# Rebalancing the per-batch step of the attention and expert pipeline: layernorm application, key splitting, Vector-engine order and up-projection order

A Trainium2 kernel in raw Bass, reviewed for correctness before it was run.

## The reference

~~~python
import numpy as np
import jax
import jax.numpy as jnp
def _softmax(x, axis=-1):
    return jax.nn.softmax(x, axis=axis)
def _gelu(x):
    return jax.nn.gelu(x, approximate=True)
def _silu(x):
    return jax.nn.silu(x)
def _sigmoid(x):
    return jax.nn.sigmoid(x)
def _layernorm(x, axis=-1, eps=1e-05):
    m = jnp.mean(x, axis=axis, keepdims=True)
    v = jnp.var(x, axis=axis, keepdims=True)
    return (x - m) / jnp.sqrt(v + eps)
def _scatter_add(tgt, idx, src, axis=0):
    return tgt.at[idx].add(src)
def _segment_sum(src, seg, n):
    return jax.ops.segment_sum(src, seg, n)
kernel_name = 'mk_xattn_ffn_d1_seqx_r4_cc21e9'
def setup_inputs(seed: int=0):
    np.random.seed(seed)
    _w = jnp.asarray
    def _rec_inputs():
        import jax
        import jax.numpy as jnp
        _rk = jax.random.key(seed)
        x = 7.22e-05 + 1 * jax.random.normal(jax.random.fold_in(_rk, 1), (32, 128, 1024), jnp.float32)
        _lenS = 128 - jax.random.randint(jax.random.fold_in(_rk, 7), (32,), 0, max(1, 128 // 4) + 1, jnp.int32)
        _lenS2 = 128 - jax.random.randint(jax.random.fold_in(_rk, 8), (32,), 0, max(1, 128 // 4) + 1, jnp.int32)
        _ctx_4096P = jax.random.normal(jax.random.fold_in(_rk, 11), (32, 16, 1024), jnp.float32)
        _ctx_4096c = jax.random.dirichlet(jax.random.fold_in(_rk, 511), 0.3 * jnp.ones((16,), jnp.float32), (32, 128))
        _ctx_4096t = jnp.einsum('bsk,bkd->bsd', _ctx_4096c, _ctx_4096P)
        _ctx_4096t = _ctx_4096t * jax.lax.rsqrt(jnp.mean(jnp.square(_ctx_4096t)) + 1e-12) * 0.953939
        ctx_4096 = 4.13588e-05 + 0.999923 * (_ctx_4096t + 0.3 * jax.random.normal(jax.random.fold_in(_rk, 611), (32, 128, 1024), jnp.float32))
        return (x, ctx_4096)
    x, ctx_4096 = _rec_inputs()
    def _L0_xattn_setup():
        import jax, jax.numpy as jnp
        import numpy as np
        HEADS = 8
        WINDOW = 16
        def _pointwise(W, b, t):
            return jnp.einsum('oc,bct->bot', W, t) + b[None, :, None]
        key = jax.random.key(seed)
        ks = jax.random.split(key, 10)
        B, C, T = (4, 128, 1024)
        s = 0.02
        return {'x': jax.random.normal(ks[0], (B, C, T), jnp.float32), 'cond': jax.random.normal(ks[1], (B, C, T), jnp.float32), 'Wq': jax.random.normal(ks[2], (C, C), jnp.float32) * s, 'bq': jnp.zeros((C,), jnp.float32), 'Wk': jax.random.normal(ks[3], (C, C), jnp.float32) * s, 'bk': jnp.zeros((C,), jnp.float32), 'Wv': jax.random.normal(ks[4], (C, C), jnp.float32) * s, 'bv': jnp.zeros((C,), jnp.float32), 'Wo': jax.random.normal(ks[5], (C, C), jnp.float32) * s, 'bo': jnp.zeros((C,), jnp.float32)}
    _L0_xattn_all = _L0_xattn_setup()
    _L0_xattn_in = {k: v for k, v in _L0_xattn_all.items() if k in ('Wq', 'bq', 'Wk', 'bk', 'Wv', 'bv', 'Wo', 'bo')}
    del _L0_xattn_all
    def _L0_ffn_setup():
        import jax, jax.numpy as jnp
        import numpy as np
        N_EXPERTS = 8
        TOP_K = 2
        D_MODEL = 1024
        RANK = 64
        key = jax.random.key(seed)
        k0, k1, k2, k3 = jax.random.split(key, 4)
        inputs = jax.random.normal(k0, (4, 512, D_MODEL), dtype=jnp.float32)
        gate_w = jax.random.normal(k1, (N_EXPERTS, D_MODEL), dtype=jnp.float32) * 0.02
        lora_A = jax.random.normal(k2, (N_EXPERTS, RANK, D_MODEL), dtype=jnp.float32) * 0.02
        lora_B = jax.random.normal(k3, (N_EXPERTS, D_MODEL, RANK), dtype=jnp.float32) * 0.02
        return {'inputs': inputs, 'gate_w': gate_w, 'lora_A': lora_A, 'lora_B': lora_B}
    _L0_ffn_all = _L0_ffn_setup()
    _L0_ffn_in = {k: v for k, v in _L0_ffn_all.items() if k in ('gate_w', 'lora_A', 'lora_B')}
    del _L0_ffn_all
    return {'x': x, 'ctx_4096': ctx_4096, 'L0_xattn_Wq': _L0_xattn_in['Wq'], 'L0_xattn_bq': _L0_xattn_in['bq'], 'L0_xattn_Wk': _L0_xattn_in['Wk'], 'L0_xattn_bk': _L0_xattn_in['bk'], 'L0_xattn_Wv': _L0_xattn_in['Wv'], 'L0_xattn_bv': _L0_xattn_in['bv'], 'L0_xattn_Wo': _L0_xattn_in['Wo'], 'L0_xattn_bo': _L0_xattn_in['bo'], 'L0_ffn_gate_w': _L0_ffn_in['gate_w'], 'L0_ffn_lora_A': _L0_ffn_in['lora_A'], 'L0_ffn_lora_B': _L0_ffn_in['lora_B']}
def reference(x, ctx_4096, L0_xattn_Wq, L0_xattn_bq, L0_xattn_Wk, L0_xattn_bk, L0_xattn_Wv, L0_xattn_bv, L0_xattn_Wo, L0_xattn_bo, L0_ffn_gate_w, L0_ffn_lora_A, L0_ffn_lora_B):
    import jax
    import jax.numpy as jnp
    def _L0_xattn_ref(x, cond, Wq, bq, Wk, bk, Wv, bv, Wo, bo):
        import jax, jax.numpy as jnp
        import numpy as np
        HEADS = 8
        WINDOW = 16
        def _pointwise(W, b, t):
            return jnp.einsum('oc,bct->bot', W, t) + b[None, :, None]
        B, C, T = x.shape
        H, W = (HEADS, WINDOW)
        hd = C // H
        scale = hd ** (-0.5)
        pad_left = W // 2
        pad_right = W - pad_left - 1
        q = _pointwise(Wq, bq, x)
        k = _pointwise(Wk, bk, cond)
        v = _pointwise(Wv, bv, cond)
        k = jnp.pad(k, ((0, 0), (0, 0), (pad_left, pad_right)))
        v = jnp.pad(v, ((0, 0), (0, 0), (pad_left, pad_right)))
        idx = jnp.arange(T)[:, None] + jnp.arange(W)[None, :]
        k_win = k[:, :, idx].reshape(B, H, hd, T, W)
        v_win = v[:, :, idx].reshape(B, H, hd, T, W)
        qh = q.reshape(B, H, hd, T)
        dots = jnp.einsum('bhdt,bhdtw->bhtw', qh, k_win) * scale
        attn = jax.nn.softmax(dots, axis=-1)
        out = jnp.einsum('bhtw,bhdtw->bhdt', attn, v_win)
        out = out.reshape(B, C, T)
        return _pointwise(Wo, bo, out)
    def _L0_ffn_ref(inputs, gate_w, lora_A, lora_B):
        import jax, jax.numpy as jnp
        import numpy as np
        N_EXPERTS = 8
        TOP_K = 2
        D_MODEL = 1024
        RANK = 64
        x = inputs.reshape(-1, inputs.shape[-1])
        T = x.shape[0]
        gate_probs = jax.nn.softmax(x @ gate_w.T, axis=-1)
        weights, sel = jax.lax.top_k(gate_probs, TOP_K)
        weights = weights / jnp.sum(weights, axis=-1, keepdims=True)
        w_full = jnp.zeros((T, N_EXPERTS), dtype=x.dtype).at[jnp.arange(T)[:, None], sel].add(weights)
        out = jnp.zeros((T, D_MODEL), dtype=x.dtype)
        for e in range(N_EXPERTS):
            y = x @ lora_A[e].T @ lora_B[e].T
            out = out + w_full[:, e:e + 1] * y
        return out.reshape(inputs.shape[:-1] + (D_MODEL,))
    x = x + _L0_xattn_ref(_layernorm(x, axis=-1), ctx_4096, L0_xattn_Wq, L0_xattn_bq, L0_xattn_Wk, L0_xattn_bk, L0_xattn_Wv, L0_xattn_bv, L0_xattn_Wo, L0_xattn_bo)
    x = x + _L0_ffn_ref(_layernorm(x, axis=-1), L0_ffn_gate_w, L0_ffn_lora_A, L0_ffn_lora_B)
    return x
_drawn_inputs = setup_inputs
def setup_inputs(seed=0):
    import zlib
    import numpy as np
    out = dict(_drawn_inputs(seed))
    spreads = {'L0_xattn_bq': (0.0, 0.8),
     'L0_xattn_bk': (0.0, 0.8),
     'L0_xattn_bv': (0.0, 0.356),
     'L0_xattn_bo': (0.0, 0.1)}
    factors = {'ctx_4096': 4.123, 'L0_xattn_Wq': 8.0, 'L0_xattn_Wk': 8.0, 'L0_xattn_Wv': 4.117}
    for name, (base, spread) in spreads.items():
        noise = np.random.default_rng([zlib.crc32(name.encode()), seed]).standard_normal(out[name].shape)
        drawn = base * np.exp(spread * noise) if base else spread * noise
        out[name] = jnp.asarray(drawn.astype(out[name].dtype))
    for name, factor in factors.items():
        out[name] = (out[name] * factor).astype(out[name].dtype)
    return out
~~~

## The kernel before

This version passed the check below.

Parts that the change does not touch are left out, as marked.

~~~python
from contextlib import ExitStack
import numpy as np
import concourse.bass as bass
from concourse import mybir
F32 = mybir.dt.float32
F32R = mybir.dt.float32r
BF16 = mybir.dt.bfloat16
U32 = mybir.dt.uint32
ALU = mybir.AluOpType
ACT = mybir.ActivationFunctionType
AX_X = mybir.AxisListType.X
P = 128
T = 1024
BATCHES = 32
HEADS = 8
HD = P // HEADS
WINDOW = 16
PAD_LEFT = WINDOW // 2
QT = 16
KT = 32
TILES = T // QT
CHUNKS = 4
CT = TILES // CHUNKS
CW = CT * KT
HT = TILES // 2
GROUPS = 4
KPAD = T + 2 * PAD_LEFT
PAIRS = 4
PW = P // PAIRS
EXPERTS = 8
RANK = 64
ER = EXPERTS * RANK
FK = T // P
EK = ER // P
HALF = T // 2
ER2 = ER // 2
DW = ER + EXPERTS
D1 = ER2 + EXPERTS
EPS = 1e-5
SCALE = HD ** -0.5
MASKED = -1e30
class Batch:
# ... lines 43 to 50 left out
    @property
    def parity(self):
        return self.c % 2
    def row(self, eng):
        return self.c if isinstance(self.j, int) and self.j == 0 else eng.snap(self.j * 2 + self.c)
def build(nc, x, ctx, wqkvo, biases, down_w, up_w, ident_in, masks_in, consts_in, out):
    with ExitStack() as stack:
        def sb(name, shape, dt=F32):
            return stack.enter_context(nc.sbuf_tensor(name, shape, dt))
        def psum(name, cols):
            return stack.enter_context(nc.psum_tensor(name, [P, cols], F32))
        def sem(name):
            return stack.enter_context(nc.semaphore(name))
# ... lines 64 to 109 left out
        bank_c = psum("bank_c", T)
        small_in = sem("small_in")
        weights_in = [sem(f"weights_in{n}") for n in range(5)]
        weights_hi, weights_lo = sem("weights_hi"), sem("weights_lo")
        masks_ready, bq_ready = sem("masks_ready"), sem("bq_ready")
        pads_zero = sem("pads_zero")
        q_diag_zero, v_diag_zero = sem("q_diag_zero"), sem("v_diag_zero")
        raw_in = sem("raw_in")
        resid_in = [sem("resid_in0"), sem("resid_in1")]
        stored = [sem("stored0"), sem("stored1")]
        q_placed, v_placed = sem("q_placed"), sem("v_placed")
        q_done, k_done, v_done = sem("q_done"), sem("k_done"), sem("v_done")
        down_done, pv_done, ht_done = sem("down_done"), sem("pv_done"), sem("ht_done")
        scores_done, o_done = sem("scores_done"), sem("o_done")
        up_done, xt_done = sem("up_done"), sem("xt_done")
        q_out, k_out, v_out = sem("q_out"), sem("k_out"), sem("v_out")
        q_part1, q_part2, k_part1, k_part2 = sem("q_part1"), sem("q_part2"), sem("k_part1"), sem("k_part2")
        gap_exp, even_out, ht_hi = sem("gap_exp"), sem("even_out"), sem("ht_hi")
        exp_done, xt_hi = sem("exp_done"), sem("xt_hi")
        v_t_done, gate_step, h_done = sem("v_t_done"), sem("gate_step"), sem("h_done")
        attn_done, attn_hi = sem("attn_done"), sem("attn_hi")
        ln1_step, xn_done, xn_hi = sem("ln1_step"), sem("xn_done"), sem("xn_hi")
        ht_lo, max_done, shifted = sem("ht_lo"), sem("max_done"), sem("shifted")
        sum_done, inv_done, prob_t_done = sem("sum_done"), sem("inv_done"), sem("prob_t_done")
        x1_done, ln2_step, xn2_done = sem("x1_done"), sem("ln2_step"), sem("xn2_done")
        ctx_hi, result_done, xt_lo = sem("ctx_hi"), sem("result_done"), sem("xt_lo")
        k_rest, k_part3 = sem("k_rest"), sem("k_part3")
        q_rest, q_part3 = sem("q_rest"), sem("q_part3")
        attn_lo, rstd1, xn_lo = sem("attn_lo"), sem("rstd1"), sem("xn_lo")
        prob_done, rstd2, ctx_lo = sem("prob_done"), sem("rstd2"), sem("ctx_lo")
        def piece(source, buffer, parts, lo, hi):
            return source[:, lo:hi], buffer[:, 0:hi - lo], parts[:, :, lo:hi]
        pieces = (piece(wqkvo, attn, w_split, 0, 4 * P),
                  piece(down_w, prob_t, down_split, 0, 3 * DW),
                  piece(down_w, resid_pair, down_split, 3 * DW, 6 * DW),
                  piece(up_w, v_diag, up_split, 0, EK * T),
                  piece(down_w, resid_pair, down_split, 6 * DW, FK * DW))
        block = stack.enter_context(nc.Block())
        def steps(eng, step):
            first, tail = 3, 5
# ... lines 150 to 160 left out
        def _(sp):
# ... lines 162 to 176 left out
            def constants():
                load_piece(0)
                sp.dma_start(consts[:], consts_in).then_inc(small_in, 16)
                sp.dma_start(bias[:], biases).then_inc(small_in, 16)
                sp.dma_start(prob[:, 0:P + CW], masks_in).then_inc(small_in, 16)
                sp.dma_start(ident[:], ident_in).then_inc(small_in, 16)
            def step(later, ahead, cur, prev, old):
                later_row, ahead_row, prev_row, old_row = (b and b.row(sp) for b in (later, ahead, prev, old))
                if prev:
                    if prev.c >= 2:
                        sp.wait_ge(stored[prev.parity], prev.turn(0))
                    if prev.c <= 1:
                        sp.wait_ge(weights_lo, 5)
                    sp.dma_start(resid[prev.parity], x[prev_row]).then_inc(resid_in[prev.parity], 16)
                if cur:
                    sp.wait_ge(scores_done, cur.count(CHUNKS, 2))
                    place_q(1)
                if ahead:
                    sp.wait_ge(xn_lo, ahead.count(1, 1))
                    sp.dma_start(raw[:], ctx[ahead_row]).then_inc(raw_in, 16)
                    if ahead.c == 0:
                        load_piece(1)
# ... lines 199 to 210 left out
                if later:
                    if later.c >= 1:
                        sp.wait_ge(ctx_lo, later.count(1, 0))
                    sp.dma_start(raw[:], x[later_row]).then_inc(raw_in, 16)
                    if later.c == 0:
                        constants()
                if ahead:
                    if ahead.c >= 1:
                        sp.wait_ge(scores_done, ahead.count(CHUNKS, 0))
                    else:
                        sp.wait_ge(q_diag_zero, 1)
                    sp.wait_ge(q_part3, ahead.count(1, 1))
                    place_q(0)
                if cur:
# ... lines 225 to 227 left out
                if old:
                    sp.wait_ge(result_done, old.count(2, 2))
                    sp.dma_start(out[old_row], resid[old.parity]).then_inc(stored[old.parity], 16)
            steps(sp, step)
            sp.wait_ge(stored[0], 16 * (BATCHES // 2))
            sp.wait_ge(stored[1], 16 * (BATCHES // 2))
        @block.tensor
        def _(pe):
# ... lines 236 to 281 left out
            def down(n, f):
# ... lines 283 to 286 left out
                if f == FK - 1:
                    last.then_inc(down_done, 1)
            def up(n, e):
                last = product(bank_a[:, n * HALF:(n + 1) * HALF], ht_split,
                               slice(e * P, (e + 1) * P), up_split,
# ... lines 292 to 295 left out
            def step(later, ahead, cur, prev, old):
                if cur:
# ... lines 298 to 303 left out
                    last.then_inc(v_done, 1)
                    pe.wait_ge(k_part3, cur.count(1, 1))
                    pe.wait_ge(q_placed, cur.count(32 * HEADS, 16 * HEADS))
                for m in range(2):
                    if m == 1 and old:
                        pe.wait_ge(xn2_done, old.count(1, 1))
                        if old.c >= 1:
                            pe.wait_ge(result_done, old.count(2, 0))
                        transposes(bank_a, xn2, range(0, 4)).then_inc(xt_done, 1)
                        transposes(bank_a, xn2, range(4, FK)).then_inc(xt_done, 1)
                    if cur:
                        open_scores(cur, m)
# ... lines 316 to 356 left out
                                pe.wait_ge(ctx_hi, ahead.count(1, 1))
                                pe.wait_ge(ctx_lo, ahead.count(1, 1))
                                pe.wait_ge(q_out, ahead.count(1, 1))
                            for n in ((0, 1), (2,), (3, 4), (5,))[s]:
                                last = project_pass(n, bank_c, 1, src_split)
                            if s == GROUPS - 1:
                                last.then_inc(k_done, 1)
                        if m == 3 and s == 2 and old:
                            pe.wait_ge(h_done, old.count(2, 2))
                            transposes(bank_a, h_sb, range(EK)).then_inc(ht_done, 1)
                if cur:
                    pe.wait_ge(v_placed, cur.count(32 * PAIRS, 16 * PAIRS))
                if old:
                    pe.wait_ge(ht_hi, old.count(1, 1))
                    pe.wait_ge(ht_lo, old.count(1, 1))
                for m in range(2):
                    if cur:
                        pe.wait_ge(prob_t_done, cur.count(CHUNKS, m + 1))
                        if cur.c >= 1:
                            pe.wait_ge(attn_done, cur.count(CHUNKS, m - 1))
                    for s in range(GROUPS):
                        if cur:
                            weighted_group(m, s)
                        if old:
                            up(m, s)
                        if m == 0 and prev:
                            if s == 0:
                                pe.wait_ge(attn_hi, prev.count(1, 1))
                                pe.wait_ge(attn_lo, prev.count(1, 1))
                                if ahead:
                                    pe.wait_ge(k_out, ahead.count(1, 1))
                                elif cur:
                                    pe.wait_ge(v_out, cur.count(1, 1))
                            for n in ((0, 1), (2,), (3, 4), (5,))[s]:
                                last = project_pass(n, bank_c, 3, attn_split)
                                if n % 3 == 2:
                                    last.then_inc(o_done, 1)
            steps(pe, step)
        @block.scalar
        def _(act):
            def split_hi(n):
                _, exact, parts = pieces[n]
                act.wait_ge(weights_in[n], 16)
                nc.scalar.activation(parts[:, 0, :], exact, ACT.Copy).then_inc(weights_hi, 1)
            split_hi(0)
            act.wait_ge(small_in, 16 * 4)
            nc.scalar.activation(mask_rows[:], prob[:, 0:P], ACT.Copy).then_inc(masks_ready, 1)
            nc.scalar.activation(mask_cols[:], prob[:, P:P + CW], ACT.Copy).then_inc(masks_ready, 1)
            nc.scalar.activation(bq_scaled[:], bias[:, 0:1], ACT.Copy, scale=SCALE).then_inc(bq_ready, 1)
            def even_heads(b, m):
                act.wait_ge(pv_done, b.count(CHUNKS, m + 1))
                if m == 0 and b.c >= 1:
                    act.wait_ge(attn_lo, b.count(1, 0))
                src = bank_b[2 + m % 2][:].rearrange("p (n h i) -> p n h i", h=2, i=QT)
                dst = attn[:, m * CT * QT:(m + 1) * CT * QT]
                nc.scalar.activation(dst.rearrange("p (n i) -> p n i", i=QT), src[:, :, 0, :],
                                     ACT.Copy, scale=consts[:, 0:1]).then_inc(even_out, 1)
            def exponentials(cur, m):
                act.wait_ge(shifted, cur.count(CHUNKS, m + 1))
                half = slice(m % 2 * CW, (m % 2 + 1) * CW)
                nc.scalar.activation(prob[:, half], prob[:, half], ACT.Exp).then_inc(exp_done, 1)
            def step(later, ahead, cur, prev, old):
                if old:
                    for n in range(2):
                        act.wait_ge(xt_done, old.count(2, n + 1))
                        if n == 0 and old.c >= 1:
                            act.wait_ge(down_done, old.count(2, 0))
                        half = slice(n * HALF, (n + 1) * HALF)
                        nc.scalar.activation(xt_split[:, 0, half], bank_a[:, half],
                                             ACT.Copy).then_inc(xt_hi, 1)
                if cur:
                    act.wait_ge(v_done, cur.count(1, 1))
                    if cur.c >= 1:
                        act.wait_ge(v_t_done, cur.count(CHUNKS, 0))
                    nc.scalar.activation(v_sb[:, PAD_LEFT:PAD_LEFT + T], bank_c[:], ACT.Identity,
                                         bias=bias[:, 2:3]).then_inc(v_out, 1)
                    if cur.c == 0:
                        split_hi(1)
# ... lines 435 to 438 left out
                if ahead:
                    act.wait_ge(q_done, ahead.count(1, 1))
                    if ahead.c >= 1:
                        act.wait_ge(q_part3, ahead.count(1, 0))
                    else:
                        act.wait_ge(bq_ready, 1)
                    nc.scalar.activation(q_sb[:].rearrange("p (h i n) -> p h n i", h=2, n=HT),
                                         bank_c[:].rearrange("p (h n i) -> p h n i", h=2, i=QT),
                                         ACT.Identity, bias=bq_scaled[:], scale=SCALE).then_inc(q_out, 1)
                    act.wait_ge(q_out, ahead.count(1, 1))
                    if ahead.c >= 1:
                        act.wait_ge(q_placed, ahead.count(32 * HEADS, 0))
                    nc.scalar.activation(q_parts[:, 0, :], q_sb[:], ACT.Copy).then_inc(q_part1, 1)
                if prev:
# ... lines 453 to 455 left out
                if old:
                    act.wait_ge(gate_step, old.count(13, 7))
                    nc.scalar.activation(gate[:, 1:2], gate[:, 0:1], ACT.Exp).then_inc(gap_exp, 1)
                if ahead:
                    act.wait_ge(q_rest, ahead.count(1, 1))
                    nc.scalar.activation(q_parts[:, 1, :], q_sb[:], ACT.Copy).then_inc(q_part2, 1)
                if cur:
                    exponentials(cur, 2)
                if old:
                    act.wait_ge(ht_done, old.count(1, 1))
                    if old.c >= 1:
                        act.wait_ge(up_done, old.count(2, 0))
                    nc.scalar.activation(ht_split[:, 0, :], bank_a[:, 0:ER], ACT.Copy).then_inc(ht_hi, 1)
                if ahead:
                    act.wait_ge(k_done, ahead.count(1, 1))
                    if ahead.c >= 1:
                        act.wait_ge(k_part3, ahead.count(1, 0))
                    nc.scalar.activation(k_sb[:], bank_c[:], ACT.Identity,
                                         bias=bias[:, 1:2]).then_inc(k_out, 1)
                    act.wait_ge(k_out, ahead.count(1, 1))
                    if ahead.c >= 1:
                        act.wait_ge(scores_done, ahead.count(CHUNKS, 0))
                    nc.scalar.activation(k_parts[:, 0, PAD_LEFT:PAD_LEFT + T], k_sb[:],
                                         ACT.Copy).then_inc(k_part1, 1)
                if cur:
                    exponentials(cur, 3)
                    even_heads(cur, 0)
                if ahead:
                    act.wait_ge(k_rest, ahead.count(1, 1))
                    nc.scalar.activation(k_parts[:, 1, PAD_LEFT:PAD_LEFT + T], k_sb[:],
                                         ACT.Copy).then_inc(k_part2, 1)
                if cur:
                    even_heads(cur, 1)
                    if cur.c == 0:
                        split_hi(4)
            steps(act, step)
        @block.vector
        def _(dve):
            def split_lo(n):
                _, exact, parts = pieces[n]
                dve.wait_ge(weights_hi, n + 1)
                nc.vector.tensor_tensor(parts[:, 1, :], exact, parts[:, 0, :].bitcast(F32),
                                        ALU.subtract).then_inc(weights_lo, 1)
            split_lo(0)
            dve.wait_ge(small_in, 16 * 4)
            def fence(semaphore, which):
                nc.vector.memset(fences[:, which:which + 1], 0.0).then_inc(semaphore, 1)
            def layernorm_stats(which, source, semaphore, batch):
                for n in range(2):
                    nc.vector.bn_stats(stats[:, which, n, :],
                                       source[:, n * HALF:(n + 1) * HALF]).then_inc(semaphore, 1)
                dve.wait_ge(semaphore, batch.count(6, 2))
                fence(semaphore, which)
                nc.vector.bn_aggr(moments[:, which, :],
                                  stats[:, which, :, :].rearrange("p a b -> p (a b)")).then_inc(semaphore, 1)
                dve.wait_ge(semaphore, batch.count(6, 4))
                nc.vector.tensor_scalar(var_eps[:, which:which + 1], moments[:, which, 1:2], EPS, None,
                                        ALU.add).then_inc(semaphore, 1)
            def layernorm_shift(which, semaphore, batch):
                nc.vector.scalar_tensor_tensor(shift[:, which:which + 1], moments[:, which, 0:1], -1.0,
                                               rstd[:, which:which + 1], ALU.mult,
                                               ALU.mult).then_inc(semaphore, 1)
                dve.wait_ge(semaphore, batch.count(6, 6))
            def join_heads(prev, m):
                dve.wait_ge(even_out, prev.count(CHUNKS, m + 1))
                src = bank_b[2 + m % 2][:].rearrange("p (n h i) -> p n h i", h=2, i=QT)
                dst = attn[:, m * CT * QT:(m + 1) * CT * QT].rearrange("p (n i) -> p n i", i=QT)
                nc.vector.scalar_tensor_tensor(dst, src[:, :, 1, :], consts[:, 1:2], dst,
                                               ALU.mult, ALU.add).then_inc(attn_done, 1)
            def choose_experts(old):
                dve.wait_ge(down_done, old.count(2, 1))
                nc.vector.tensor_copy(logits[:], bank_a[:, ER2:D1]).then_inc(gate_step, 1)
                dve.wait_ge(gate_step, old.count(13, 1))
                fence(gate_step, 2)
                nc.vector.max(top[:], logits[:]).then_inc(gate_step, 1)
# ... lines 531 to 535 left out
                nc.vector.tensor_tensor(gate[:, 0:1], top[:, 1:2], top[:, 0:1],
                                        ALU.subtract).then_inc(gate_step, 1)
                dve.wait_ge(gap_exp, old.count(1, 1))
                nc.vector.tensor_scalar(gate[:, 2:3], gate[:, 1:2], 1.0, None, ALU.add).then_inc(gate_step, 1)
                dve.wait_ge(gate_step, old.count(13, 8))
                nc.vector.reciprocal(gate[:, 3:4], gate[:, 2:3]).then_inc(gate_step, 1)
                dve.wait_ge(gate_step, old.count(13, 9))
                nc.vector.tensor_tensor(gate[:, 4:5], gate[:, 1:2], gate[:, 3:4], ALU.mult).then_inc(gate_step, 1)
                dve.wait_ge(gate_step, old.count(13, 10))
                for n in range(2):
                    nc.vector.tensor_scalar(pick[:, n, :], consts[:, 4:4 + EXPERTS],
                                            top_atf[:, n:n + 1], gate[:, 3 + n:4 + n],
                                            ALU.is_equal, ALU.mult).then_inc(gate_step, 1)
                dve.wait_ge(gate_step, old.count(13, 12))
                nc.vector.tensor_tensor(pick[:, 2, :], pick[:, 0, :], pick[:, 1, :],
                                        ALU.add).then_inc(gate_step, 1)
                dve.wait_ge(gate_step, old.count(13, 13))
            def weigh_experts(old, n):
# ... lines 554 to 557 left out
                nc.vector.tensor_tensor(
                    h_sb[:, n * ER2:(n + 1) * ER2].rearrange("p (e r) -> p e r", r=RANK),
                    bank_a[:, n * HALF:n * HALF + ER2].rearrange("p (e r) -> p e r", r=RANK),
                    pick[:, 2, experts].unsqueeze(2).broadcast_to([P, EXPERTS // 2, RANK]),
                    ALU.mult).then_inc(h_done, 1)
            def scores_shift(cur, m):
                cols = slice(m * CT, (m + 1) * CT)
                scores = bank_b[m % 2][:].rearrange("p (n j) -> p n j", j=KT)
# ... lines 566 to 570 left out
                nc.vector.tensor_tensor(prob[:, m % 2 * CW:(m % 2 + 1) * CW].rearrange("p (n j) -> p n j", j=KT), scores,
                                        row_max[:, cols].unsqueeze(2).broadcast_to([P, CT, KT]),
                                        ALU.subtract).then_inc(shifted, 1)
            def weights_sum(cur, m):
                cols = slice(m * CT, (m + 1) * CT)
                dve.wait_ge(exp_done, cur.count(CHUNKS, m + 1))
                nc.vector.tensor_reduce(row_sum[:, cols],
                                        prob[:, m % 2 * CW:(m % 2 + 1) * CW].rearrange("p (n j) -> p n j", j=KT),
                                        AX_X, ALU.add).then_inc(sum_done, 1)
                dve.wait_ge(sum_done, cur.count(CHUNKS, m + 1))
                if m == 0 and cur.c >= 1:
                    dve.wait_ge(prob_done, cur.count(CHUNKS, 0))
                nc.vector.reciprocal(row_inv[:, cols], row_sum[:, cols]).then_inc(inv_done, 1)
            def weights_transpose(cur, m):
                dve.wait_ge(prob_done, cur.count(CHUNKS, m + 1))
                if cur.c >= 1:
# ... lines 587 to 589 left out
            def add_mixture(old, n):
                y = resid[old.parity][:, n * HALF:(n + 1) * HALF]
                dve.wait_ge(up_done, old.count(2, n + 1))
                nc.vector.tensor_tensor(y, bank_a[:, n * HALF:(n + 1) * HALF], y,
                                        ALU.add).then_inc(result_done, 1)
            def step(later, ahead, cur, prev, old):
                if ahead:
                    dve.wait_ge(xn_done, ahead.count(1, 1))
                    if cur:
                        dve.wait_ge(v_done, cur.count(1, 1))
                    nc.vector.tensor_copy(src_split[:, 0, :], raw[:]).then_inc(xn_hi, 1)
                if old:
                    for n in range(2):
                        half = slice(n * HALF, (n + 1) * HALF)
                        dve.wait_ge(xt_hi, old.count(2, n + 1))
                        nc.vector.tensor_tensor(xt_split[:, 1, half], bank_a[:, half],
                                                xt_split[:, 0, half].bitcast(F32),
                                                ALU.subtract).then_inc(xt_lo, 1)
                if cur:
                    scores_shift(cur, 0)
                if cur:
                    for h in range(2):
                        dve.wait_ge(v_out, cur.count(1, 1))
                        if cur.c >= 1:
                            dve.wait_ge(v_placed, cur.count(32 * PAIRS, 16 * PAIRS * (h - 1)))
                        windows = bass.AP(tensor=v_sb[:].tensor, offset=h * HT * QT,
                                          ap=[[KPAD, P], [QT, HT], [1, KT]])
                        nc.vector.transpose(v_t[:, h, :].rearrange("p (c n) -> p n c", n=HT),
                                            windows).then_inc(v_t_done, 2)
                    if cur.c == 0:
                        split_lo(1)
                        split_lo(2)
                        split_lo(3)
                    weights_sum(cur, 0)
                    scores_shift(cur, 1)
                if prev:
                    join_heads(prev, 2)
                if cur:
                    weights_transpose(cur, 0)
                    weights_sum(cur, 1)
                if ahead:
                    dve.wait_ge(raw_in, ahead.count(32, 32))
                    dve.wait_ge(q_done, ahead.count(1, 1))
                    nc.vector.tensor_copy(src_split[:, 0, :], raw[:]).then_inc(ctx_hi, 1)
                if prev:
                    join_heads(prev, 3)
                    dve.wait_ge(attn_done, prev.count(CHUNKS, CHUNKS))
                    if prev.c >= 1:
                        dve.wait_ge(o_done, prev.count(2, 0))
                    nc.vector.tensor_copy(attn_split[:, 0, :], attn[:]).then_inc(attn_hi, 1)
                if old:
                    choose_experts(old)
                    weigh_experts(old, 0)
                if cur:
                    weights_transpose(cur, 1)
                if old:
                    weigh_experts(old, 1)
                if cur:
                    scores_shift(cur, 2)
                    weights_sum(cur, 2)
                if old:
                    dve.wait_ge(ht_hi, old.count(1, 1))
                    nc.vector.tensor_tensor(ht_split[:, 1, :], bank_a[:, 0:ER],
                                            ht_split[:, 0, :].bitcast(F32),
                                            ALU.subtract).then_inc(ht_lo, 1)
                if ahead:
                    dve.wait_ge(k_part1, ahead.count(1, 1))
                    nc.vector.tensor_tensor(k_sb[:], k_sb[:],
                                            k_parts[:, 0, PAD_LEFT:PAD_LEFT + T],
                                            ALU.subtract).then_inc(k_rest, 1)
                if cur:
                    scores_shift(cur, 3)
                if prev:
                    x1 = resid[prev.parity]
                    dve.wait_ge(resid_in[prev.parity], prev.turn(1))
                    for n in range(2):
                        half = slice(n * HALF, (n + 1) * HALF)
                        dve.wait_ge(o_done, prev.count(2, n + 1))
                        nc.vector.scalar_tensor_tensor(x1[:, half], bank_c[:, half], bias[:, 3:4],
                                                       x1[:, half], ALU.add,
                                                       ALU.add).then_inc(x1_done, 1)
                    dve.wait_ge(x1_done, prev.count(2, 2))
                    layernorm_stats(1, x1, ln2_step, prev)
                if later:
                    dve.wait_ge(raw_in, later.count(32, 16))
                    layernorm_stats(0, raw, ln1_step, later)
                if cur:
                    weights_transpose(cur, 2)
                    weights_sum(cur, 3)
                if ahead:
                    k_part = k_parts[:, :, PAD_LEFT:PAD_LEFT + T]
                    dve.wait_ge(k_part2, ahead.count(1, 1))
                    nc.vector.tensor_tensor(k_part[:, 2, :], k_sb[:], k_part[:, 1, :],
                                            ALU.subtract).then_inc(k_part3, 1)
                if cur:
                    join_heads(cur, 0)
                if prev:
                    dve.wait_ge(rstd2, prev.count(1, 1))
                    layernorm_shift(1, ln2_step, prev)
                    if prev.c >= 1:
                        dve.wait_ge(xt_done, prev.count(2, 0))
                    nc.vector.tensor_scalar(xn2[:], x1[:], rstd[:, 1:2], shift[:, 1:2], ALU.mult,
                                            ALU.add).then_inc(xn2_done, 1)
                if later:
                    dve.wait_ge(rstd1, later.count(1, 1))
                    layernorm_shift(0, ln1_step, later)
                    nc.vector.tensor_scalar(raw[:], raw[:], rstd[:, 0:1], shift[:, 0:1], ALU.mult,
                                            ALU.add).then_inc(xn_done, 1)
                if old:
                    add_mixture(old, 0)
                if cur:
                    weights_transpose(cur, 3)
                    join_heads(cur, 1)
                if old:
                    add_mixture(old, 1)
                if cur and cur.c == 0:
                    split_lo(4)
            steps(dve, step)
        @block.gpsimd
        def _(pool):
            for padded in (k_parts[:], v_sb[:].unsqueeze(1)):
                nc.gpsimd.memset(padded[:, :, 0:PAD_LEFT], 0.0).then_inc(pads_zero, 1)
                nc.gpsimd.memset(padded[:, :, PAD_LEFT + T:KPAD], 0.0).then_inc(pads_zero, 1)
            nc.gpsimd.memset(q_diag[:], 0.0).then_inc(q_diag_zero, 1)
            pool.wait_ge(small_in, 16 * 4)
            def weights_norm(cur, m):
                cols = slice(m * CT, (m + 1) * CT)
                pool.wait_ge(inv_done, cur.count(CHUNKS, m + 1))
                p3 = prob[:, m % 2 * CW:(m % 2 + 1) * CW].rearrange("p (n j) -> p n j", j=KT)
                nc.gpsimd.tensor_tensor(p3, p3, row_inv[:, cols].unsqueeze(2).broadcast_to([P, CT, KT]),
                                        ALU.mult).then_inc(prob_done, 1)
            def step(later, ahead, cur, prev, old):
                if ahead:
                    pool.wait_ge(xn_hi, ahead.count(1, 1))
                    nc.gpsimd.tensor_tensor(src_split[:, 1, :], raw[:], src_split[:, 0, :].bitcast(F32),
                                            ALU.subtract).then_inc(xn_lo, 1)
                if cur:
                    if cur.c == 0:
                        pool.wait_ge(weights_lo, 4)
                        nc.gpsimd.memset(v_diag[:], 0.0).then_inc(v_diag_zero, 1)
                    weights_norm(cur, 0)
                    weights_norm(cur, 1)
                if ahead:
                    pool.wait_ge(q_part1, ahead.count(1, 1))
                    nc.gpsimd.tensor_tensor(q_sb[:], q_sb[:], q_parts[:, 0, :],
                                            ALU.subtract).then_inc(q_rest, 1)
                    pool.wait_ge(ctx_hi, ahead.count(1, 1))
                    nc.gpsimd.tensor_tensor(src_split[:, 1, :], raw[:], src_split[:, 0, :].bitcast(F32),
                                            ALU.subtract).then_inc(ctx_lo, 1)
                if prev:
                    pool.wait_ge(attn_hi, prev.count(1, 1))
                    nc.gpsimd.tensor_tensor(attn_split[:, 1, :], attn[:], attn_split[:, 0, :].bitcast(F32),
                                            ALU.subtract).then_inc(attn_lo, 1)
                if ahead:
                    pool.wait_ge(q_part2, ahead.count(1, 1))
                    nc.gpsimd.tensor_tensor(q_parts[:, 2, :], q_sb[:], q_parts[:, 1, :],
                                            ALU.subtract).then_inc(q_part3, 1)
                if cur:
                    weights_norm(cur, 2)
                if prev:
                    pool.wait_ge(ln2_step, prev.count(6, 5))
                    nc.gpsimd.tensor_tensor(rstd[:, 1:2], var_eps[:, 1:2], consts[:, 2:3],
                                            ALU.pow).then_inc(rstd2, 1)
                if later:
                    pool.wait_ge(ln1_step, later.count(6, 5))
                    nc.gpsimd.tensor_tensor(rstd[:, 0:1], var_eps[:, 0:1], consts[:, 2:3],
                                            ALU.pow).then_inc(rstd1, 1)
                if cur:
                    weights_norm(cur, 3)
            steps(pool, step)
def shape_constants():
    rows = np.arange(P)
    mask_rows = (rows[:, None] == rows[None, :] % QT).astype(np.float32)
    key = np.arange(CW) % KT
    inside = (key[None, :] >= rows[:, None]) & (key[None, :] < rows[:, None] + WINDOW)
    mask_cols = np.where(inside | (rows[:, None] >= QT), 0.0, MASKED).astype(np.float32)
    consts = np.zeros((P, 4 + EXPERTS), np.float32)
    consts[:, 0] = rows // HD % 2 == 0
    consts[:, 1] = rows // HD % 2 == 1
    consts[:, 2] = -0.5
# ... lines 770 to 772 left out
def kernel(**inputs):
# ... lines 774 to 783 left out
    down = down.T.reshape(FK, P, DW).transpose(1, 0, 2).reshape(P, FK * DW)
    up = a["L0_ffn_lora_B"].transpose(0, 2, 1).reshape(EK, P, T).transpose(1, 0, 2).reshape(P, EK * T)
    ident, masks, consts = shape_constants()
    arrays = {
# ... lines 788 to 792 left out
    args = [nc.dram_tensor(k, v.shape, mybir.dt.from_np(v.dtype), kind="ExternalInput").ap()
            for k, v in arrays.items()]
    out = nc.dram_tensor("out", x.shape, mybir.dt.float32, kind="ExternalOutput").ap()
# ... lines 796 to 799 left out
~~~

## The change

The change takes load off the Vector engine in each pipeline step. Both layernorm applications move to the Scalar engine as `ACT.Identity` with per-partition scale and bias, and the two subtractions that split the keys move to GpSimd. On the Vector engine the first softmax chunks now run ahead of the two value transposes, so the weights of chunk 0 reach the matmuls sooner. On the Tensor engine the expert up-projection is issued after the output projection of the same group, and its `ht_hi`/`ht_lo` waits move down to the first use.

~~~diff
--- before.py
+++ after.py
@@ -132,10 +132,9 @@
         ht_lo, max_done, shifted = sem("ht_lo"), sem("max_done"), sem("shifted")
         sum_done, inv_done, prob_t_done = sem("sum_done"), sem("inv_done"), sem("prob_t_done")
         x1_done, ln2_step, xn2_done = sem("x1_done"), sem("ln2_step"), sem("xn2_done")
         ctx_hi, result_done, xt_lo = sem("ctx_hi"), sem("result_done"), sem("xt_lo")
-        k_rest, k_part3 = sem("k_rest"), sem("k_part3")
-        q_rest, q_part3 = sem("q_rest"), sem("q_part3")
+        q_rest, q_part3, k_rest, k_part3 = sem("q_rest"), sem("q_part3"), sem("k_rest"), sem("k_part3")
         attn_lo, rstd1, xn_lo = sem("attn_lo"), sem("rstd1"), sem("xn_lo")
         prob_done, rstd2, ctx_lo = sem("prob_done"), sem("rstd2"), sem("ctx_lo")
         def piece(source, buffer, parts, lo, hi):
             return source[:, lo:hi], buffer[:, 0:hi - lo], parts[:, :, lo:hi]
@@ -365,21 +364,16 @@
                             pe.wait_ge(h_done, old.count(2, 2))
                             transposes(bank_a, h_sb, range(EK)).then_inc(ht_done, 1)
                 if cur:
                     pe.wait_ge(v_placed, cur.count(32 * PAIRS, 16 * PAIRS))
-                if old:
-                    pe.wait_ge(ht_hi, old.count(1, 1))
-                    pe.wait_ge(ht_lo, old.count(1, 1))
                 for m in range(2):
                     if cur:
                         pe.wait_ge(prob_t_done, cur.count(CHUNKS, m + 1))
                         if cur.c >= 1:
                             pe.wait_ge(attn_done, cur.count(CHUNKS, m - 1))
                     for s in range(GROUPS):
                         if cur:
                             weighted_group(m, s)
-                        if old:
-                            up(m, s)
                         if m == 0 and prev:
                             if s == 0:
                                 pe.wait_ge(attn_hi, prev.count(1, 1))
                                 pe.wait_ge(attn_lo, prev.count(1, 1))
@@ -390,8 +384,13 @@
                             for n in ((0, 1), (2,), (3, 4), (5,))[s]:
                                 last = project_pass(n, bank_c, 3, attn_split)
                                 if n % 3 == 2:
                                     last.then_inc(o_done, 1)
+                        if old:
+                            if m == s == 0:
+                                pe.wait_ge(ht_hi, old.count(1, 1))
+                                pe.wait_ge(ht_lo, old.count(1, 1))
+                            up(m, s)
             steps(pe, step)
         @block.scalar
         def _(act):
             def split_hi(n):
@@ -479,8 +478,18 @@
                                          ACT.Copy).then_inc(k_part1, 1)
                 if cur:
                     exponentials(cur, 3)
                     even_heads(cur, 0)
+                if prev:
+                    act.wait_ge(ln2_step, prev.count(6, 6))
+                    if prev.c >= 1:
+                        act.wait_ge(xt_done, prev.count(2, 0))
+                    nc.scalar.activation(xn2[:], resid[prev.parity], ACT.Identity, bias=shift[:, 1:2],
+                                         scale=rstd[:, 1:2]).then_inc(xn2_done, 1)
+                if later:
+                    act.wait_ge(ln1_step, later.count(6, 6))
+                    nc.scalar.activation(raw[:], raw[:], ACT.Identity, bias=shift[:, 0:1],
+                                         scale=rstd[:, 0:1]).then_inc(xn_done, 1)
                 if ahead:
                     act.wait_ge(k_rest, ahead.count(1, 1))
                     nc.scalar.activation(k_parts[:, 1, PAD_LEFT:PAD_LEFT + T], k_sb[:],
                                          ACT.Copy).then_inc(k_part2, 1)
@@ -514,9 +523,8 @@
             def layernorm_shift(which, semaphore, batch):
                 nc.vector.scalar_tensor_tensor(shift[:, which:which + 1], moments[:, which, 0:1], -1.0,
                                                rstd[:, which:which + 1], ALU.mult,
                                                ALU.mult).then_inc(semaphore, 1)
-                dve.wait_ge(semaphore, batch.count(6, 6))
             def join_heads(prev, m):
                 dve.wait_ge(even_out, prev.count(CHUNKS, m + 1))
                 src = bank_b[2 + m % 2][:].rearrange("p (n h i) -> p n h i", h=2, i=QT)
                 dst = attn[:, m * CT * QT:(m + 1) * CT * QT].rearrange("p (n i) -> p n i", i=QT)
@@ -607,8 +615,15 @@
                                                 ALU.subtract).then_inc(xt_lo, 1)
                 if cur:
                     scores_shift(cur, 0)
                 if cur:
+                    weights_sum(cur, 0)
+                    scores_shift(cur, 1)
+                if prev:
+                    join_heads(prev, 2)
+                if cur:
+                    weights_transpose(cur, 0)
+                    weights_sum(cur, 1)
                     for h in range(2):
                         dve.wait_ge(v_out, cur.count(1, 1))
                         if cur.c >= 1:
                             dve.wait_ge(v_placed, cur.count(32 * PAIRS, 16 * PAIRS * (h - 1)))
@@ -619,15 +634,8 @@
                     if cur.c == 0:
                         split_lo(1)
                         split_lo(2)
                         split_lo(3)
-                    weights_sum(cur, 0)
-                    scores_shift(cur, 1)
-                if prev:
-                    join_heads(prev, 2)
-                if cur:
-                    weights_transpose(cur, 0)
-                    weights_sum(cur, 1)
                 if ahead:
                     dve.wait_ge(raw_in, ahead.count(32, 32))
                     dve.wait_ge(q_done, ahead.count(1, 1))
                     nc.vector.tensor_copy(src_split[:, 0, :], raw[:]).then_inc(ctx_hi, 1)
@@ -651,13 +659,8 @@
                     dve.wait_ge(ht_hi, old.count(1, 1))
                     nc.vector.tensor_tensor(ht_split[:, 1, :], bank_a[:, 0:ER],
                                             ht_split[:, 0, :].bitcast(F32),
                                             ALU.subtract).then_inc(ht_lo, 1)
-                if ahead:
-                    dve.wait_ge(k_part1, ahead.count(1, 1))
-                    nc.vector.tensor_tensor(k_sb[:], k_sb[:],
-                                            k_parts[:, 0, PAD_LEFT:PAD_LEFT + T],
-                                            ALU.subtract).then_inc(k_rest, 1)
                 if cur:
                     scores_shift(cur, 3)
                 if prev:
                     x1 = resid[prev.parity]
@@ -675,27 +678,16 @@
                     layernorm_stats(0, raw, ln1_step, later)
                 if cur:
                     weights_transpose(cur, 2)
                     weights_sum(cur, 3)
-                if ahead:
-                    k_part = k_parts[:, :, PAD_LEFT:PAD_LEFT + T]
-                    dve.wait_ge(k_part2, ahead.count(1, 1))
-                    nc.vector.tensor_tensor(k_part[:, 2, :], k_sb[:], k_part[:, 1, :],
-                                            ALU.subtract).then_inc(k_part3, 1)
                 if cur:
                     join_heads(cur, 0)
                 if prev:
                     dve.wait_ge(rstd2, prev.count(1, 1))
                     layernorm_shift(1, ln2_step, prev)
-                    if prev.c >= 1:
-                        dve.wait_ge(xt_done, prev.count(2, 0))
-                    nc.vector.tensor_scalar(xn2[:], x1[:], rstd[:, 1:2], shift[:, 1:2], ALU.mult,
-                                            ALU.add).then_inc(xn2_done, 1)
                 if later:
                     dve.wait_ge(rstd1, later.count(1, 1))
                     layernorm_shift(0, ln1_step, later)
-                    nc.vector.tensor_scalar(raw[:], raw[:], rstd[:, 0:1], shift[:, 0:1], ALU.mult,
-                                            ALU.add).then_inc(xn_done, 1)
                 if old:
                     add_mixture(old, 0)
                 if cur:
                     weights_transpose(cur, 3)
@@ -745,16 +737,26 @@
                     nc.gpsimd.tensor_tensor(q_parts[:, 2, :], q_sb[:], q_parts[:, 1, :],
                                             ALU.subtract).then_inc(q_part3, 1)
                 if cur:
                     weights_norm(cur, 2)
+                if ahead:
+                    pool.wait_ge(k_part1, ahead.count(1, 1))
+                    nc.gpsimd.tensor_tensor(k_sb[:], k_sb[:],
+                                            k_parts[:, 0, PAD_LEFT:PAD_LEFT + T],
+                                            ALU.subtract).then_inc(k_rest, 1)
                 if prev:
                     pool.wait_ge(ln2_step, prev.count(6, 5))
                     nc.gpsimd.tensor_tensor(rstd[:, 1:2], var_eps[:, 1:2], consts[:, 2:3],
                                             ALU.pow).then_inc(rstd2, 1)
                 if later:
                     pool.wait_ge(ln1_step, later.count(6, 5))
                     nc.gpsimd.tensor_tensor(rstd[:, 0:1], var_eps[:, 0:1], consts[:, 2:3],
                                             ALU.pow).then_inc(rstd1, 1)
+                if ahead:
+                    k_part = k_parts[:, :, PAD_LEFT:PAD_LEFT + T]
+                    pool.wait_ge(k_part2, ahead.count(1, 1))
+                    nc.gpsimd.tensor_tensor(k_part[:, 2, :], k_sb[:], k_part[:, 1, :],
+                                            ALU.subtract).then_inc(k_part3, 1)
                 if cur:
                     weights_norm(cur, 3)
             steps(pool, step)
 def shape_constants():
~~~

## The check

The check is the build for the chip, then a run in the instruction-level simulator with its race detector on. The run must end, and the outputs must be finite and agree with the reference within bounds. The ways it can end:

A. it passes
B. a data race: two accesses to the same memory (SBUF, PSUM or DRAM) that nothing orders, a PSUM bank conflict among them
C. a semaphore race: a wait that different increments can meet, or an increment or clear that is not ordered with a wait and can change what the wait sees
D. deadlock or hang: instructions wait on each other for ever, whether the build finds the cycle, the simulator stops, or the run times out
E. NaN or inf turns up in an output or on the way
F. wrong values: finite, but they differ from the reference by more than the check allows
G. a read of memory that was never written or still holds another tile's data, or an access out of bounds
H. the build refuses the kernel: no space, an operand or instruction that the hardware rules do not allow, or a check of the builder such as low-precision accumulation
I. the chip stops the program with an error

## The review, before the run

**Vector order in the first full step (`cur.c == 0`), the place of least trust.** The block with the value transposes and `split_lo(1)`, `split_lo(2)`, `split_lo(3)` used to come before `weights_sum(cur, 0)`. It now comes after `weights_transpose(cur, 0)` and `weights_sum(cur, 1)`. Two other users depend on where those splits stand, besides the `weights_lo` waits on Sync and Tensor.

- **GpSimd.** Its `if cur:` part at `cur.c == 0` still begins with `pool.wait_ge(weights_lo, 4)` and the `v_diag` memset, and only then runs `weights_norm(cur, 0)`.
  - `weights_lo` is raised only by `split_lo`. `split_lo(0)` in the preamble gives 1, and splits 1 to 3 give 2, 3 and 4.
  - `weights_transpose(cur, 0)` opens with `dve.wait_ge(prob_done, cur.count(CHUNKS, m + 1))`, which is 1 at batch 0. `prob_done` is raised only by `weights_norm`.
  - Vector therefore stands at `prob_done >= 1` with splits 1 to 3 behind it in program order. GpSimd stands at `weights_lo >= 4` with the value at 1, and `weights_norm(cur, 0)` is behind that wait. Neither wait can be met.
  - The Trainium skill (PSUM — Partial Sum Buffer) states that the Vector and GpSimd queues are strict FIFO, so nothing behind either wait can overtake it.
  - In the old order the splits ran first, `weights_lo` reached 4, and GpSimd went on.
- **`prob_t`.** Piece 1 of the down weights is staged in `prob_t[:, 0:3 * DW]`, 1560 columns. `split_lo(1)` must read it before a transpose of weights writes there. Moving only the GpSimd wait would expose this: the low part would be computed from probabilities. The hang stops the kernel before that write.

**Earlier steps.** With only `later`, then with `ahead.c == 0`, no weights are transposed, so both steps finish. GpSimd does `k_rest`, `rstd1`, `k_part3`. Scalar does `k_part1`, the layernorm apply, `k_part2`. `rstd1` precedes the `k_part2` wait, so no cycle forms there.

**Layernorm on Scalar.**
- Scalar waits for step 6 (`ln1_step`/`ln2_step`). The increments are two `bn_stats`, fence, `bn_aggr`, `var_eps` and shift, which make six.
- `rstd` from GpSimd is covered because Vector waits on `rstd1`/`rstd2` before the shift.
- `x1` is covered by the Vector wait on `x1_done`. `raw` is covered by `raw_in` and by the Vector wait on the second `bn_stats`.
- Reuse of `rstd`, `shift` and `moments` for layernorm 0 is ordered by the Vector wait on `xn_done` in the next step.
- For layernorm 1 the chain is `xn2_done`, `xt_done`, `xt_hi`, then Vector. Dropping the Vector wait on step 6 is therefore safe.
- Overwriting `xn2` waits for `xt_done` at `prev.count(2, 0)`.
- One fused multiply-add replaces two Vector operations, which is harmless numerically.

**Key split on GpSimd.** The chain `k_out`, `k_part1`, `k_rest`, `k_part2`, `k_part3` is intact. Scalar waits for `k_part3` before it rewrites `k_sb`. All operands are in SBUF, and the `q` split already uses the same form.

**Up-projection order.** `up` writes `bank_a` and the output projection writes `bank_c`. The `ht` waits still precede the first `up`, and `up` needs nothing from the passes now ahead of it. The attention and `k_out` waits come from work that does not need this batch's `up`. Safe.

**Semaphore declarations.** The same names are only regrouped. Safe.

**Steady state (`cur.c >= 1`).** The GpSimd wait on `weights_lo` is absent. The later value transposes feed `v_placed`, which the Tensor engine needs only after the scores. No cycle was found, but the run never gets that far.

The failure is an unsatisfiable set of waits, the first kind of kernel hang in the Trainium skill (Debugging Trainium Hangs). It does not depend on timing.

A 2%, B 2%, C 1%, D 92%, E 0.5%, F 1%, G 0.5%, H 0.5%, I 0.5%

Forecast: D.

## The result

The version deadlocked.

~~~text
DeadlockException: Deadlock detected!
simulate(): machine quiescent with 22 timeline(s) still parked — deadlock:
  core 0 I-5306: parked on SemWait { wait: SyncWait { sync_type: semaphore, id: 162, ant_name: Some("q_rest"), wait_mode: sem_ge_imm, wait_value: Some(2), wait_reg: None }, receive_overhead_ns: 8 }
  core 0 I-5308: parked on DeviceAcquire { device: Engine { engine: Activation, component: WAIT_STAGE }, role: OTHER, parts: DeviceParts { mask: 65535, mode: 0 } }
  core 0 I-5310: parked on DeviceAcquire { device: Engine { engine: Activation, component: WAIT_STAGE }, role: OTHER, parts: DeviceParts { mask: 65535, mode: 0 } }
  core 0 I-5799: parked on SemWait { wait: SyncWait { sync_type: semaphore, id: 169, ant_name: Some("prob_done"), wait_mode: sem_ge_imm, wait_value: Some(1), wait_reg: None }, receive_overhead_ns: 7 }
  core 0 I-5801: parked on DeviceAcquire { device: Engine { engine: DVE, component: WAIT_STAGE }, role: OTHER, parts: DeviceParts { mask: 65535, mode: 0 } }
  core 0 I-5803: parked on DeviceAcquire { device: Engine { engine: DVE, component: WAIT_STAGE }, role: OTHER, parts: DeviceParts { mask: 65535, mode: 0 } }
  core 0 I-5804: parked on DeviceAcquire { device: Engine { engine: DVE, component: WAIT_STAGE }, role: OTHER, parts: DeviceParts { mask: 65535, mode: 0 } }
  core 0 I-7000: parked on SemWait { wait: SyncWait { sync_type: semaphore, id: 107, ant_name: Some("weights_lo"), wait_mode: sem_ge_imm, wait_value: Some(4), wait_reg: None }, receive_overhead_ns: 35 }
  core 0 I-7002: parked on DeviceAcquire { device: Engine { engine: Pool, component: WAIT_STAGE }, role: OTHER, parts: DeviceParts { mask: 65535, mode: 0 } }
  core 0 I-7004: parked on DeviceAcquire { device: Engine { engine: Pool, component: WAIT_STAGE }, role: OTHER, parts: DeviceParts { mask: 65535, mode: 0 } }
  core 0 I-7006: parked on DeviceAcquire { device: Engine { engine: Pool, component: WAIT_STAGE }, role: OTHER, parts: DeviceParts { mask: 65535, mode: 0 } }
  core 0 I-7008: parked on DeviceAcquire { device: Engine { engine: Pool, component: WAIT_STAGE }, role: OTHER, parts: DeviceParts { mask: 65535, mode: 0 } }
  core 0 I-7010: parked on DeviceAcquire { device: Engine { engine: Pool, component: WAIT_STAGE }, role: OTHER, parts: DeviceParts { mask: 65535, mode: 0 } }
  core 0 I-7012: parked on DeviceAcquire { device: Engine { engine: Pool, component: WAIT_STAGE }, role: OTHER, parts: DeviceParts { mask: 65535, mode: 0 } }
[cut]
~~~

## The repair

A later version passed the same check. Against the failing version:

~~~diff
--- before.py
+++ after.py
@@ -610,37 +610,37 @@
                     for n in range(2):
                         half = slice(n * HALF, (n + 1) * HALF)
                         dve.wait_ge(xt_hi, old.count(2, n + 1))
                         nc.vector.tensor_tensor(xt_split[:, 1, half], bank_a[:, half],
                                                 xt_split[:, 0, half].bitcast(F32),
                                                 ALU.subtract).then_inc(xt_lo, 1)
                 if cur:
                     scores_shift(cur, 0)
                 if cur:
+                    if cur.c == 0:
+                        split_lo(1)
+                        split_lo(2)
+                        split_lo(3)
                     weights_sum(cur, 0)
                     scores_shift(cur, 1)
                 if prev:
                     join_heads(prev, 2)
                 if cur:
                     weights_transpose(cur, 0)
                     weights_sum(cur, 1)
                     for h in range(2):
                         dve.wait_ge(v_out, cur.count(1, 1))
                         if cur.c >= 1:
                             dve.wait_ge(v_placed, cur.count(32 * PAIRS, 16 * PAIRS * (h - 1)))
                         windows = bass.AP(tensor=v_sb[:].tensor, offset=h * HT * QT,
                                           ap=[[KPAD, P], [QT, HT], [1, KT]])
                         nc.vector.transpose(v_t[:, h, :].rearrange("p (c n) -> p n c", n=HT),
                                             windows).then_inc(v_t_done, 2)
-                    if cur.c == 0:
-                        split_lo(1)
-                        split_lo(2)
-                        split_lo(3)
                 if ahead:
                     dve.wait_ge(raw_in, ahead.count(32, 32))
                     dve.wait_ge(q_done, ahead.count(1, 1))
                     nc.vector.tensor_copy(src_split[:, 0, :], raw[:]).then_inc(ctx_hi, 1)
                 if prev:
                     join_heads(prev, 3)
                     dve.wait_ge(attn_done, prev.count(CHUNKS, CHUNKS))
                     if prev.c >= 1:
                         dve.wait_ge(o_done, prev.count(2, 0))
~~~

## Which parts matter

Each of these was run through the same check:

- only the part of the repair at lines 619 to 619 (from `weights_sum(cur, 0)`) of the failing version: failed with a data race ("RaceCondition: Single-core race (core 0) / READ(resid_pair) without proper synchronization with prior op WRITE(resid_pair) that updates weights_in4 to 16, but this READ only waited on weights_in4 >= 0. The prior op is SDMA packets on HWDGE queue of SP (qSPDynamicHW) engines 0,1,2,3,4,5,6,7,8,9,10,11,12,13,14,15 (#28 on engine 0). / Prior Instruction I-87 :  SP DMACopy wait:S[weights_lo]>=3 out=[dt.float32@resid_pair_set:[[2048, 128], [1, 1040]]] in=[dt.float32@down_w_set+3120:[[4160, 128], [1, 1040]]] queue=qSPDynamicHW mode=Copy oob_is_err=True cce_op=A")
- only the part of the repair at lines 634 to 637 (from `if cur.c == 0:`) of the failing version: deadlocked, as before

## Why

The fault is the position of `split_lo(1)`, `split_lo(2)` and `split_lo(3)` on the Vector engine in the step where `cur.c == 0`. The change moved `weights_sum(cur, 0)`, `scores_shift(cur, 1)`, `weights_transpose(cur, 0)` and `weights_sum(cur, 1)` ahead of the value transposes. The splits sat with those transposes, so they ended up behind `weights_transpose(cur, 0)`.

The two queues in that step, in code order:

- **Vector:** `weights_sum(cur, 0)`, `scores_shift(cur, 1)`, then `weights_transpose(cur, 0)`, which opens with `dve.wait_ge(prob_done, cur.count(CHUNKS, m + 1))`. The value transposes and the three splits come later.
- **GpSimd:** `pool.wait_ge(weights_lo, 4)`, then the `v_diag` memset, then `weights_norm(cur, 0)`, which is the first to raise `prob_done`.

In the printed code `weights_lo` is raised only in `split_lo`. The preamble's `split_lo(0)` gives 1. The splits that would bring it to 4 stand behind Vector's wait, and the increment that Vector needs stands behind GpSimd's wait. Each waits for the other.

The report shows both: DVE I-5799 parked on `prob_done`, value 1, and Pool I-7000 parked on `weights_lo`, value 4. In the printed code, a DVE wait for `prob_done` of 1 fits only chunk 0 at `c == 0`.

Scalar's wait on `q_rest` of 2 is a consequence. GpSimd raises `q_rest` for `ahead` after `weights_norm(cur, 1)`, behind the same stuck wait. The DeviceAcquire entries are on the wait stages of the same three engines, so they fit instructions queued behind these waits.

**The repair** is one move: the guarded splits go ahead of `weights_sum(cur, 0)` and leave their later place. `weights_lo` can then reach 4 before Vector first waits on `prob_done`. GpSimd clears `v_diag` and normalises chunk 0, and Vector goes on.

It is a cure. The wait on 4 protects real data, because piece 3 is staged in `v_diag` and `split_lo(3)` must read it before the memset. The move also puts `split_lo(1)`, which reads piece 1 from `prob_t`, back before the transposes of weights that write `prob_t`.

The part runs show that both halves are needed:

- **Insertion only.** The run ended in a race instead of the deadlock, but the splits are now issued twice. The DMA of piece 4 into `resid_pair` waits for `weights_lo` of 3, which the first `split_lo(2)` satisfies. The second `split_lo(2)` reads `resid_pair` again after that DMA was released and does not wait on `weights_in4`. The race names exactly that buffer. The message does not name the reading instruction; the full repair passes without the second copy, so that copy is most likely the reader.
- **Removal only.** No split of pieces 1 to 3 is left, so `weights_lo` cannot reach 4, and the run deadlocked as before.

The rest of the change stayed in the version that passed, so it is not to blame: layernorm on Scalar, the key split on GpSimd, the order of the up-projection, the moved value transposes and the regrouped declarations.

The evidence does not settle where the Tensor and Sync engines stood, since the report is cut. Moving GpSimd's wait and memset behind its first normalisations was not run. It would let weights be transposed into `prob_t` before `split_lo(1)` reads it.

## On a chip

It would hang on a chip too, and independently of timing: two in-order queues each wait for an increment that stands behind the other's wait. This rests on the code and on the Trainium skill, whose page PSUM — Partial Sum Buffer states that the Vector and GpSimd queues are strict FIFO and whose page Debugging Trainium Hangs lists an unsatisfiable set of semaphore waits as a cause of hangs.

## The review in hindsight

The review was right, and it named the two waits that form the cycle, with the values that the tool reported for them. The deciding step was to ask what else depends on a block of first-batch work that moved only because it sat beside the value transposes: "Two other users depend on where those splits stand." It then counted `weights_lo` as 1 after the preamble. It placed `pool.wait_ge(weights_lo, 4)` before `weights_norm(cur, 0)` on GpSimd, and the `prob_done` wait before the splits on Vector.

It also saw that relocating only the GpSimd wait would leave `split_lo(1)` reading `prob_t` too late. That points to moving the splits, which is what the repair did. It did not mention that Scalar would stop on `q_rest`, but that wait only follows from the GpSimd one. Its other findings of safety agree with the repaired version, which keeps those parts and passed.

## What to carry to other kernels

When a block of instructions moves within one engine's queue, list every semaphore that the block raises, including work guarded for the first trip only. For each, find every waiter on the other engines and check that nothing now ahead of the block needs, directly or through a further engine, an increment standing behind such a waiter. Move one-time work as a true move: the insertion alone here issued the splits twice and ended in a race with the reload of a staging buffer, and the removal alone left the wait unmeetable.
